# A change to a kernel

A Trainium2 kernel in raw Bass. Each change is traced through the code before it is run; then its result is given, and at the end why.

## The inputs

From the reference program:

~~~python
kernel_name = 'mk_conv_preact_d2_conv_nchw128_r4_fb5ca2'
~~~

The reference program's inputs, by name, type and shape:

~~~text
x: float32 [2, 32, 64, 64]
L0_conv_offset_w: float32 [8, 32, 3, 3]
L0_conv_offset_b: float32 [8]
L0_conv_weight_w: float32 [4, 32, 3, 3]
L0_conv_weight_b: float32 [4]
L0_conv_proj_w: float32 [32, 32, 1, 1]
L0_conv_bn_gamma: float32 [32]
L0_conv_bn_beta: float32 [32]
L1_conv_w_p: float32 [18, 32, 3, 3]
L1_conv_b_p: float32 [18]
L1_conv_w_m: float32 [9, 32, 3, 3]
L1_conv_b_m: float32 [9]
L1_conv_w_conv: float32 [32, 32, 3, 3]
~~~

## The kernel

This version passes the check below. Parts that the changes do not touch are left out, as marked.

~~~python
from contextlib import ExitStack
from itertools import zip_longest
import concourse.bass as bass
from concourse import mybir
ALU = mybir.AluOpType
ACT = mybir.ActivationFunctionType
F32 = mybir.dt.float32
I32 = mybir.dt.int32
U32 = mybir.dt.uint32
AX_X = mybir.AxisListType.X
P = 128
B, C, H, W = 2, 32, 64, 64
HW = H * W
CORNERS = P // C
WP = W + 2
FLAT = (H + 2) * WP
TT = 4
GPIX = TT * P
GROWS = GPIX // W
GB = HW // GPIX
NG = B * GB
XPARTS = 2
PT = 34
TAB = P * PT
CHUNKS = [range(a, min(a + TT, PT)) for a in range(0, PT, TT)]
PCHUNKS = [range(a, min(a + 16, PT)) for a in range(0, PT, 16)]
S_OF = (4, 9)
HI_OF = (W - 1, W + 1)
BASE_OF = (WP + 1, 0)
REACH = 2
SIDE = 2 * REACH + 1
WIN = SIDE * SIDE
MARGIN = P
GT = 5
DT = 9 - GT
REACH1 = 5
WROWS = 2 * REACH1 + 2
# ... lines 38 to 43 left out
def build(nc, x, conv_w0, conv_w1, bias0, bias1, grid0, grid1, grid2, rows, steps, steps1, columns,
          spread, w4, wd, gamma, beta, ident,
          fold_proj, out):
    with ExitStack() as ctx:
        def sb(name, shape, dt=F32):
            return ctx.enter_context(nc.sbuf_tensor(name, shape, dt))
        def psum(name, shape):
            return ctx.enter_context(nc.psum_tensor(name, shape, F32))
        def sem(name):
            return ctx.enter_context(nc.semaphore(name))
        table = [[nc.dram_tensor(f"table{l}{b}", [TAB, P], F32, kind="Internal").ap() for b in range(B)]
                 for l in range(2)]
        positions = nc.dram_tensor("positions", [MARGIN + TAB + MARGIN, C], F32, kind="Internal").ap()
        raw = sb("raw", [P, B, HW])
        xn = sb("xn", [P, B, FLAT])
        y0 = sb("y0", [P, NG, GPIX])
# ... lines 60 to 65 left out
        step1 = sb("step1", [P, WROWS])
# ... lines 67 to 71 left out
        idn = sb("idn", [P, P])
# ... lines 73 to 77 left out
        trow = sb("trow", [P, PT, P])
# ... lines 79 to 86 left out
        idx = sb("idx", [P, 2, TT * 9], U32)
# ... lines 88 to 97 left out
        far1 = sb("far1", [P, 1])
        far_top = sb("far_top", [1, 1])
        far_flag = sb("far_flag", [1, 1], I32)
        off1 = sb("off1", [P, NG])
        off1_top = sb("off1_top", [P, 1])
# ... lines 103 to 113 stand in the diff
        window = [shared[:, t * WIN * C:(t + 1) * WIN * C] for t in range(TT)]
        wprod = [shared[:, (TT + k) * WIN * C:(TT + k + 1) * WIN * C] for k in range(2)]
        sampT = shared[:, 0:9 * GPIX].rearrange("p (s n) -> p s n", s=9)
        samples = [shared[:, 0:(GT + 1) * GPIX].rearrange("p (s n) -> p s n", s=GT + 1),
                   sb("samples1", [P, GT + 1, GPIX])[:]]
        chat = [shared[:, (GT + 1) * GPIX:(GT + 3) * GPIX].rearrange("p (k n) -> p k n", k=2),
                prow[:].rearrange("p t c -> p (t c)")[:, 0:2 * GPIX].rearrange("p (k n) -> p k n", k=2)]
        xcol = [y0[:, b * GB:(b + 1) * GB, :].rearrange("p a n -> p (a n)")[:, 0:XROWS * C] for b in range(B)]
# ... lines 122 to 128 left out
        ps_x = [psum(f"ps_x{k}", [P, GPIX]) for k in range(2)] + [ps_later[:, GPIX:2 * GPIX]]
# ... lines 130 to 137 left out
        dve_step = sem("dve_step")
# ... lines 139 to 154 left out
        index = sem("index")
        arrived = [[sem(f"arrived{l}{t}") for t in range(TT)] for l in range(2)]
        used = sem("used")
# ... lines 158 to 171 left out
        xcol_clear = sem("xcol_clear")
        xcol_in = [sem(f"xcol_in{b}") for b in range(B)]
        spread_mm = sem("spread_mm")
        spread_read = sem("spread_read")
        chat_abs = sem("chat_abs")
# ... lines 177 to 184 stand in the diff
        off_known = sem("off_known")
        trans = sem("trans")
        trans_copied = sem("trans_copied")
        out_mm = sem("out_mm")
        out_copied = sem("out_copied")
        stored = [sem(f"stored{k}") for k in range(2)]
        again = {k: sem(f"again_{k}") for k in (
            "ready", "tab_mm", "tab_copied", "tab_out", "conv_raw", "conv_sb", "conv_mm", "conv_read", "logit",
            "gate", "index", "used", "summed", "turned", "ysumT_copied", "y_mm", "y_copied", "step", "taken", "turning")}
        again_arrived = [sem(f"again_arrived{t}") for t in range(TT)]
        anew = {k: sem(f"anew_{k}") for k in (
            "ready", "conv_raw", "conv_sb", "conv_mm", "conv_read", "logit", "gate", "index", "used", "trans",
            "trans_copied", "out_mm", "out_copied", "stored", "step", "taken")}
        anew_arrived = [sem(f"anew_arrived{t}") for t in range(TT)]
        block = ctx.enter_context(nc.Block())
        EARLY = [(idn[:], ident), (wconv[0][:], conv_w0), (bias[0][:], bias0), (grid[0][:], grid0),
# ... lines 201 to 204 left out
        LATER += [(dst[64 * g:64 * (g + 1), :], src) for g in range(2) for dst, src in ((gam, gamma), (bet, beta))]
# ... lines 206 to 217 left out
        SLOT = {(k, i): 2 * k + i % 2 for k, i in ORDER}
# ... lines 219 to 230 left out
        def table_view(tab, chunk):
            return tab.rearrange("(p t) w -> p t w", p=P)[:, chunk.start:chunk.stop, :]
# ... lines 233 to 244 left out
        def _(sp):
# ... lines 246 to 251 left out
            for dst, src in LATER:
                sp.dma_start(dst, src).then_inc(later_in, 16)
            def send(tab, rows_of, chunks, n0, copied, done):
                for c, chunk in enumerate(chunks):
                    sp.wait_ge(copied, n0 + c + 1)
                    sp.dma_start(table_view(tab, chunk), rows_of[:, chunk.start:chunk.stop, :]).then_inc(done, 16)
            def load_columns(b):
                sp.wait_ge(tab_out[f"1{b}"], 16 * len(CHUNKS))
                sp.wait_ge(xcol_clear, b + 1)
                for h in range(2):
                    src = bass.AP(table[1][b].tensor, (WP + 1) * P, [[P, W], [WP * P, H], [1, C]])
                    dst = xcol[b][W * h:W * (h + 1), (XTOP + 1) * C:(XTOP + 1 + H) * C]
                    sp.dma_start(dst.rearrange("p (r c) -> p r c", c=C), src).then_inc(xcol_in[b], 16)
            send(table[0][0], trow, CHUNKS, 0, tab_copied, tab_out["00"])
# ... lines 266 to 271 left out
            for n in range(GB * TT):
# ... lines 273 to 275 left out
                for h in range(P // W):
                    i = n * (P // W) + h
                    first = MARGIN + (1 - REACH) * WP + i + 1 - REACH
                    src = bass.AP(positions.tensor, first * C, [[WP * C, W], [WP * C, SIDE], [1, SIDE * C]])
                    sp.dma_start(window[t][W * h:W * (h + 1), :].rearrange("p (y n) -> p y n", y=SIDE),
                                 src).then_inc(win_in[t], 16)
            with sp.If(is_far(sp)):
                send(table[0][1], trow, CHUNKS, 0, again["tab_copied"], again["tab_out"])
            send(table[1][0], trow, CHUNKS, len(CHUNKS) + len(PCHUNKS), tab_copied, tab_out["10"])
# ... lines 285 to 290 left out
            for g, rows in ROWS_IN.items():
                send(table[1][1], trow, [CHUNKS[c] for c in rows], 2 * len(CHUNKS) + len(PCHUNKS) + rows[0],
# ... lines 293 to 302 left out
            with sp.If(is_off(sp)):
                for b in range(B):
                    with sp.Fori(0, GB) as i:
                        sp.wait_ge(anew["out_copied"], b * GB + i + 1)
                        sp.dma_start(out[b].rearrange("c h w -> c (h w)")[:, bass.ds(i * GPIX, GPIX)],
                                     fin_anew).then_inc(anew["stored"], 16)
                sp.wait_ge(anew["stored"], 16 * NG)
        @block.gpsimd
        def _(pool):
            def normalise(l, b):
                pool.wait_ge(affine, AFFINE[l, b])
                for g, r0, r1 in SHARES[l, b]["pool"]:
                    nc.gpsimd.tensor_scalar(shifted_view(b, g, r0, r1), raw_view(b, g, r0, r1),
# ... lines 316 to 325 stand in the diff
            nc.gpsimd.memset(xn[:, 1, :], 0.0).then_inc(pads_zero, 1)
            nc.gpsimd.memset(zero[:], 0.0).then_inc(pads_zero, 1)
            pool.wait_ge(pads_zero, 3)
            normalise(0, 0)
            pool.wait_ge(tab_out["00"], 16 * len(CHUNKS))
            with pool.Fori(0, GB // 2) as i:
                for u in range(2):
                    g = 2 * i + u
                    pool.wait_ge(index, g + 1)
                    for t in range(TT):
                        pool.wait_ge(used, g * TT + t + 1)
                        pool.sem_inc(slot_taken, 1)
                        gather(table[0][0], 4, u, t, arrived[0][t])
            with pool.If(is_far(pool)):
                pool.wait_ge(again["tab_out"], 16 * len(CHUNKS))
                with pool.Fori(0, GB) as i:
                    pool.wait_ge(again["index"], i + 1)
                    pool.sem_inc(again["taken"], 1)
                    for t in range(TT):
                        gather(table[0][1], 4, 0, t, again_arrived[t])
            def add_layer0(b):
                for k in POOL_ADDS[b]:
# ... lines 348 to 350 left out
                    nc.gpsimd.tensor_tensor(view, view, y0[:, g, :], ALU.add).then_inc(pool_added, 1)
# ... lines 352 to 355 left out
            for b in range(B):
                pool.wait_ge(tab_out[f"1{b}"], 16 * len(CHUNKS))
                with pool.Fori(0, GB // 2) as i:
                    for u in range(2):
                        g = b * GB + 2 * i + u
                        pool.wait_ge(index, GB + g + 1)
                        for t in range(TT):
                            pool.wait_ge(used, (GB + g) * TT + t + 1)
                            pool.sem_inc(slot_taken, 1)
                            gather(table[1][b], GT, u, t, arrived[1][t])
            with pool.If(is_off(pool)):
                for b in range(B):
                    with pool.Fori(0, GB) as i:
# ... lines 369 to 375 stand in the diff
                act.dma_start(dst, src).then_inc(early_in, 16)
            def root(n, col):
                act.wait_ge(gn_var, n)
                nc.scalar.activation(std[:, col:col + 1], mv[:, col, 1:2], ACT.Sqrt).then_inc(gn_std, 1)
            def normalise(l, b, part=slice(None)):
# ... lines 381 to 403 left out
            def exps(slot, n, made, done):
                act.wait_ge(made, n + 1)
                nc.scalar.activation(mod[:, slot, 0:TT * 4], shifted[:, slot, :], ACT.Exp).then_inc(done, 1)
# ... lines 407 to 409 left out
            def copy_y(k, g, folded, n_folded, done):
                act.wait_ge(folded, n_folded)
                nc.scalar.activation(y0[:, bass.ds(g, 1), :].rearrange("p a n -> p (a n)"),
                                     (ps_x[2] if k == 0 else ps_o)[:, :], ACT.Copy).then_inc(done, 1)
# ... lines 414 to 417 left out
            def copy_sums0(k, i):
                if i >= 1:
                    act.wait_ge(y_mm[k], i)
                copy_sums(k, win_summed if k else turned, TT * (i + 1), ps_x[k], ysumT_copied[k])
# ... lines 422 to 426 left out
            copy_rows(trow, P, CHUNKS[:5], 0, tab_mm, tab_copied)
            root(2, 1)
            copy_rows(trow, P, CHUNKS[5:], 5, tab_mm, tab_copied)
# ... lines 430 to 486 left out
            def copy_samples(g, u, t):
                tile = g * TT + t
                for j in range(2):
                    act.wait_ge(trans, tile * 2 + j + 1)
                    nc.scalar.activation(samples[u][:, 3 * j:3 * j + 3, t * P:(t + 1) * P],
                                         ps_x[j][:, 0:3 * P].rearrange("p (k n) -> p k n", k=3),
                                         ACT.Copy).then_inc(trans_copied, 1)
# ... lines 494 to 517 left out
            def group(g, u, more=2, free=None):
                first = isinstance(g, int) and g == 0
# ... lines 520 to 557 left out
            with act.If(is_off(act)):
                act.wait_ge(anew["ready"], 1)
                act.wait_ge(stored[0], 16 * TT * NG // 2)
                for b in range(B):
                    with act.Fori(b * GB, (b + 1) * GB) as g:
                        copy_conv(1, g, 0, anew["conv_raw"], anew["conv_sb"])
                        act.wait_ge(anew["logit"], g + 1)
                        nc.scalar.activation(mod[:, 0, :].rearrange("p (t s) -> p t s", s=9),
                                             coord[:, 0, :].rearrange("p (t n) -> p t n", n=27)[:, :, 18:27],
                                             ACT.Sigmoid).then_inc(anew["gate"], 1)
                        for t in range(TT):
                            for j in range(3):
                                act.wait_ge(anew["trans"], (g * TT + t) * 3 + j + 1)
                                nc.scalar.activation(sampT[:, 3 * j:3 * j + 3, t * P:(t + 1) * P],
                                                     ps_x[j][:, 0:3 * P].rearrange("p (k n) -> p k n", k=3),
                                                     ACT.Copy).then_inc(anew["trans_copied"], 1)
                        act.wait_ge(anew["out_mm"], g + 1)
                        nc.scalar.activation(fin_anew, ps_o[0:C, :], ACT.Copy).then_inc(anew["out_copied"], 1)
        @block.tensor
        def _(pe):
            def normalised(l, b):
                for done, e in ((norm_act, "act"), (norm_dve, "dve"), (norm_pool, "pool")):
                    pe.wait_ge(done, NORM[e][l, b])
            def make_rows(l, b, width, chunks, n0, copied, made, banks=ps_tab):
                for c, chunk in enumerate(chunks):
# ... lines 583 to 585 left out
                    for k, t in enumerate(chunk):
                        dst = banks[n % len(banks)][:, k * width:(k + 1) * width]
                        src = xn[0:width, b, t:t + PT * (P - 1) + 1:PT]
                        last = nc.tensor.transpose(dst, src, idn[0:width, 0:width])
                    last.then_inc(made, 1)
            def convolve(l, b, r, made, blocks=range(4)):
                v = xn[:, b, :].rearrange("p (r c) -> p r c", c=WP)
                for k in blocks:
                    ty, tx = 2 * (k // 2), 2 * (k % 2)
                    last = nc.tensor.matmul(ps_raw[0:3 * S_OF[l], :], wconv[l][:, k, :],
                                            v[:, bass.ds(r + ty, GROWS), tx:tx + W], start=(k == 0), stop=(k == 3))
                if 3 in blocks:
                    last.then_inc(made, 1)
            def turn_conv(l, k, made):
                N = 3 * S_OF[l]
                for t in range(TT):
                    last = nc.tensor.transpose(ps_conv[l][:, t, 0:N], conv_out[k][0:N, t * P:(t + 1) * P],
                                               idn[0:N, 0:N])
                last.then_inc(made, 1)
# ... lines 605 to 616 left out
            def turn_sums(t, ready, n, done):
                pe.wait_ge(ready, n + 1)
                nc.tensor.transpose(ps_x[0][:, t * P:(t + 1) * P], ysum[:, t % 2, :], idn[:]).then_inc(done, 1)
            cuts = list(range(0, WIN * C, P))
            cuts = cuts[:1] + cuts[-1:] + cuts[1:-1]
            def sum_windows(i, t):
                pe.wait_ge(win_used, i * TT + t + 1)
                for q, a in enumerate(cuts):
                    m = min(P, WIN * C - a)
                    last = nc.tensor.matmul(ps_x[1][0:m, t * P:(t + 1) * P], wprod[t % 2][:, a:a + m], idn[:],
                                            start=(q == 0), stop=(q == len(cuts) - 1))
                last.then_inc(win_summed, 1)
# ... lines 629 to 652 left out
            for i in range(GB):
# ... lines 654 to 658 left out
                if i == GB - 1:
                    pe.wait_ge(far_in, 1)
                    nc.tensor.transpose(ps_tab[0][0:1, 0:P], far1[:, 0:1], idn[:]).then_inc(far_turned, 1)
# ... lines 662 to 680 left out
            with pe.If(is_far(pe)):
                pe.wait_ge(again["ready"], 1)
                make_rows(0, 1, P, CHUNKS, 0, again["tab_copied"], again["tab_mm"])
                with pe.Fori(0, GB) as i:
# ... lines 685 to 692 left out
                    nc.tensor.matmul(ps_x[2][:, :], fold[:], ysumT[:, 0, :], start=True,
                                     stop=True).then_inc(again["y_mm"], 1)
            def spread_columns(g, k):
                if 2 * g + k:
                    pe.wait_ge(chat_abs, 2 * g + k)
                if g >= 2:
                    pe.wait_ge(v_mm, TT * DT * (g - 1))
                nc.tensor.matmul(ps_raw[:, :], spr[:, k, :], conv_out[g % 2][:], start=True,
                                 stop=True).then_inc(spread_mm, 1)
            def interpolate(tile, pair):
                g, t = tile // TT, tile % TT
                b, r = g // GB, (g % GB) * GROWS + 2 * t
                if t == 0 and pair == 0:
# ... lines 706 to 708 left out
                if tile:
                    pe.wait_ge(v_read, 2 * tile + pair - 1)
                for h in range(2):
                    top = r + (GT + 2 * pair + h) // 3 - 1
                    nc.tensor.matmul(ps_dense[pair][:, h * GPIX:h * GPIX + WROWS * C],
                                     chat[g % 2][W * h:W * (h + 1), pair, t * P:(t + 1) * P],
# ... lines 715 to 733 stand in the diff
                for s in steps_of:
                    for t in tiles:
                        a, z = t * P, (t + 1) * P
                        if s < GT:
                            w, m = w4sb[:, s, :], samples[g % 2][:, s, a:z]
                        elif s == GT:
                            w, m = wdsb[:], samples[g % 2][:, GT, a:z]
                        else:
                            at = (g % GB) * GPIX
                            w, m = idn[:, 0:C], raw[:, b, at + a:at + z]
                        last = nc.tensor.matmul(bank[C * t:C * (t + 1), 0:P], w, m, start=(s == 0),
                                                stop=(s == GT + 1))
                if GT + 1 in steps_of and tiles.stop == TT:
                    last.then_inc(out_mm, 1)
# ... lines 748 to 765 left out
            for g in range(NG):
# ... lines 767 to 772 left out
                for t in range(TT):
# ... lines 774 to 814 left out
                    if g == NG - 2 and t == 0:
                        pe.wait_ge(off_in, 1)
                        pe.wait_ge(chat_abs, 2 * NG)
                        nc.tensor.transpose(ps_raw[0:1, 0:P], off1_top[:, 0:1], idn[:]).then_inc(off_turned, 1)
# ... lines 819 to 821 left out
                    if g == NG - 1 and t >= 1:
                        convolve_samples(g, ps_raw, range(GT + 2), range(t - 1, t))
            convolve_samples(NG - 1, ps_raw, range(GT + 2), range(TT - 1, TT))
            with pe.If(is_off(pe)):
                for b in range(B):
                    with pe.Fori(b * GB, (b + 1) * GB) as g:
                        pe.wait_ge(anew["ready"], g + 1)
                        convolve(1, b, (g - b * GB) * GROWS, anew["conv_raw"])
                        pe.wait_ge(anew["conv_sb"], g + 1)
                        pe.sem_inc(anew["taken"], 1)
                        turn_conv(1, 0, anew["conv_mm"])
                        for t in range(TT):
                            pe.wait_ge(anew["used"], g * TT + t + 1)
                            for j in range(3):
                                n = (g * TT + t) * 3 + j
                                if t:
                                    pe.wait_ge(anew["trans_copied"], n - 2)
# ... lines 839 to 845 stand in the diff
                            nc.tensor.matmul(ps_o[0:C, :], w4sb[:, s, :], sampT[:, s, :], start=(s == 0), stop=False)
                        nc.tensor.matmul(ps_o[0:C, :], idn[:, 0:C],
                                         raw[:, b, bass.ds((g - b * GB) * GPIX, GPIX)],
                                         start=False, stop=True).then_inc(anew["out_mm"], 1)
        @block.vector
        def _(dve):
# ... lines 852 to 860 left out
            def loop(start, end, steps_each, body):
                first = at["step"]
                with dve.Fori(start, end) as i:
                    lap[0] = (i - start) * steps_each
                    body(i)
                    assert at["step"] == first + steps_each, at["step"] - first
                lap[0] = 0
                at["step"] = first + (end - start) * steps_each
# ... lines 869 to 879 left out
            def aggregate(col):
                a, z = (0, NG) if col == 2 else (col * GB, (col + 1) * GB)
                link(nc.vector.bn_aggr(mv[:, col, :], stats[:, a:z, :]))
                nc.vector.tensor_scalar(mv[:, col, 1:2], mv[:, col, 1:2], BN_EPS if col == 2 else GN_EPS,
                                        None, ALU.add).then_inc(gn_var, 1)
            def normalise(l, b):
                dve.wait_ge(affine, AFFINE[l, b])
                dve.wait_ge(pads_zero, 3)
                for g, r0, r1 in SHARES[l, b]["dve"]:
                    nc.vector.tensor_scalar(shifted_view(b, g, r0, r1), raw_view(b, g, r0, r1),
                                            aff[C * g:C * (g + 1), b, 0:1], aff[C * g:C * (g + 1), b, 1:2],
                                            ALU.mult, ALU.add).then_inc(norm_dve, 1)
            usual = dict(conv_mm=conv_mm, conv_read=conv_read, logit=logit, gate=gate, index=index)
            def coordinates(l, g, slot, n, on, taps=None):
                D = S_OF[l]
                S = taps or (4, GT)[l]
                N = TT * S
                co = coord[:, slot, 0:3 * TT * D].rearrange("p (t n) -> p t n", n=3 * D)
                dve.wait_ge(on["conv_mm"], n + 1)
                if l == 1 and taps is None:
                    nc.vector.tensor_reduce(off1[:, bass.ds(g, 1)], ps_conv[1][:, :, GT:9], mybir.AxisListType.XY,
                                            ALU.max, apply_absolute_value=True)
                nc.vector.tensor_tensor(co, ps_conv[l][:, :, 0:3 * D],
                                        grid[2 if taps else l][:].unsqueeze(1).broadcast_to([P, TT, 3 * D]),
                                        ALU.add).then_inc(on["conv_read"], 1)
                dve.wait_ge(on["conv_read"], n + 1)
                part = co[:, :, D:D + S] if l == 0 else co[:, :, 0:S]
                ins = nc.vector.tensor_tensor(part, part,
                                              rowpos[:, bass.ds(g * TT, TT)].unsqueeze(2).broadcast_to([P, TT, S]),
                                              ALU.add)
# ... lines 910 to 922 left out
            def indices(l, slot, n, on, taps=None):
# ... lines 924 to 930 left out
                nc.vector.tensor_tensor(idx[:, slot, 0:N], rowidx[:, 0:N], fl[:, N:2 * N],
                                        ALU.add).then_inc(on["index"], 1)
# ... lines 933 to 939 left out
            def corner_weights(l, slot, n, on, taps=None):
                S = taps or (4, GT)[l]
# ... lines 942 to 975 left out
            def next_places(g, u, k, made):
                N = TT * GT
# ... lines 978 to 984 left out
                if k == 0:
                    dve.wait_ge(conv_mm, n + 1)
                    nc.vector.tensor_reduce(off1[:, bass.ds(g, 1)], ps_conv[1][:, :, GT:9], mybir.AxisListType.XY,
                                            ALU.max, apply_absolute_value=True)
                elif k == 1:
                    nc.vector.tensor_tensor(co, ps_conv[1][:, :, 0:3 * D],
                                            grid[1][:].unsqueeze(1).broadcast_to([P, TT, 3 * D]),
                                            ALU.add).then_inc(conv_read, 1)
                elif k == 2:
                    dve.wait_ge(conv_read, n + 1)
                    part = co[:, :, 0:GT]
                    nc.vector.tensor_tensor(part, part,
                                            rowpos[:, bass.ds(g * TT, TT)].unsqueeze(2).broadcast_to([P, TT, GT]),
                                            ALU.add).then_inc(logit, 1)
                elif k == 3:
                    dve.wait_ge(logit, n + 1)
                    made["pos"] = mark(nc.vector.tensor_scalar(
                        po.rearrange("p (r t s) -> p r t s", r=2, t=TT),
                        co[:, :, 0:2 * D].rearrange("p t (r s) -> p r t s", r=2)[:, :, :, 0:GT],
                        0.0, float(HI_OF[1]), ALU.max, ALU.min))
                elif k == 4:
                    made["dist"] = mark(nc.vector.tensor_tensor(
                        rdist[:].rearrange("p (t s) w -> p t s w", t=TT),
                        co[:, :, GT:9].unsqueeze(3).broadcast_to([P, TT, DT, WROWS]),
                        step1[:].unsqueeze(1).unsqueeze(1).broadcast_to([P, TT, DT, WROWS]), ALU.subtract))
# ... lines 1010 to 1019 left out
                elif k == 8:
                    dve.wait_ge(chain[0], made["dist"])
                    made["dist"] = mark(nc.vector.tensor_scalar(dist, dist, 1.0, 0.0, ALU.add, ALU.max))
# ... lines 1023 to 1028 left out
                elif k == 11:
                    dve.wait_ge(index, GB + g)
                    made["row"] = mark(nc.vector.tensor_scalar(rowidx[:, 0:N], fl[:, 0:N], float(WP),
                                                               float(BASE_OF[1]), ALU.mult, ALU.add))
                elif k == 12:
                    dve.wait_ge(chain[0], made["frac"])
                    made["frac"] = mark(nc.vector.tensor_scalar(fr[:, :, 0], fr[:, :, 1], -1.0, 1.0,
                                                                ALU.mult, ALU.add))
                elif k == 13:
                    dve.wait_ge(gate, n + 1)
                    dve.wait_ge(chain[0], made["frac"])
# ... lines 1040 to 1052 stand in the diff
                elif k == 16:
                    dve.wait_ge(used, (GB + g) * TT)
                    dve.wait_ge(chain[0], made["frac"])
                    made["wgt"] = mark(nc.vector.tensor_tensor(
                        wgt[:, u, 0:4 * N].rearrange("p (n y x) -> p n y x", y=2, x=2),
                        fr[:, 0:N, :].unsqueeze(3).broadcast_to([P, N, 2, 2]),
                        fr[:, N:2 * N, :].unsqueeze(2).broadcast_to([P, N, 2, 2]), ALU.mult))
                elif k == 19:
                    dve.wait_ge(chain[0], made["wgt"])
# ... lines 1062 to 1095 stand in the diff
                co = coord[:, slot, 0:3 * N].rearrange("p (t n) -> p t n", n=12)
                if k == 0:
                    dve.wait_ge(conv_mm, n + 1)
                    nc.vector.tensor_tensor(co, ps_conv[0][:, :, 0:12],
                                            grid[0][:].unsqueeze(1).broadcast_to([P, TT, 12]),
                                            ALU.add).then_inc(conv_read, 1)
                elif k == 1:
                    dve.wait_ge(conv_read, n + 1)
                    made["co"] = mark(nc.vector.tensor_tensor(
                        co[:, :, 4:8], co[:, :, 4:8],
                        rowpos[:, g * TT:(g + 1) * TT].unsqueeze(2).broadcast_to([P, TT, 4]), ALU.add))
                elif k == 2:
                    made["top"] = mark(nc.vector.tensor_reduce(sf[:, 0, :], co[:, :, 8:12], AX_X, ALU.max))
                elif k == 3:
                    dve.wait_ge(chain[0], made["top"])
                    nc.vector.tensor_tensor(shifted[:, slot, :].rearrange("p (t s) -> p t s", s=4), co[:, :, 8:12],
# ... lines 1112 to 1119 left out
            def next_softmax(i, kind, k, slot, sf, dst, made):
                m = mod[:, slot, 0:4 * TT].rearrange("p (t s) -> p t s", s=4)
                if k == 11:
                    dve.wait_ge(gate, AT[kind, i] + 1)
                    made["soft"] = mark(nc.vector.tensor_reduce(sf[:, 1, :], m, AX_X, ALU.add))
# ... lines 1125 to 1132 left out
            def next_gather_places(i, k, made):
# ... lines 1134 to 1151 left out
                elif k == 9:
                    dve.wait_ge(index, i)
                    made["row"] = mark(nc.vector.tensor_scalar(rowidx[:, 0:N], fl[:, 0:N], float(WP),
                                                               float(BASE_OF[0]), ALU.mult, ALU.add))
                elif k == 10:
                    dve.wait_ge(chain[0], made["frac"])
                    made["frac"] = mark(nc.vector.tensor_scalar(fr[:, :, 0], fr[:, :, 1], -1.0, 1.0,
                                                                ALU.mult, ALU.add))
# ... lines 1160 to 1168 left out
                elif k == 15:
                    dve.wait_ge(chain[0], made["row"])
                    nc.vector.tensor_tensor(idx[:, u, 0:N], rowidx[:, 0:N], fl[:, N:2 * N],
                                            ALU.add).then_inc(index, 1)
                elif k == 16:
                    dve.wait_ge(used, TT * i)
# ... lines 1175 to 1179 left out
            def next_window_weights(i, k, made):
# ... lines 1181 to 1184 left out
                slot = SLOT[1, i]
                if k <= 4:
                    next_logits(i, 1, k, slot, po, wsoft, made)
# ... lines 1188 to 1209 left out
                elif k == 10:
                    dve.wait_ge(chain[0], made["hat"])
                    made["hat"] = mark(nc.vector.tensor_scalar(hat[:], hat[:], 1.0, 0.0, ALU.add, ALU.max))
                elif k <= 13:
                    next_softmax(i, 1, k, slot, wsoft, own, made)
# ... lines 1215 to 1224 left out
                elif k == 16:
# ... lines 1226 to 1228 left out
                    made["wwgt"] = mark(nc.vector.tensor_reduce(
                        wwgt[:, i % 2], hats[:].rearrange("p (t s) y x -> p t (y x) s", s=4), AX_X, ALU.add))
            def weigh_windows(i, t):
                n = i * TT + t
                dve.wait_ge(win_in[t], 32 * (i + 1))
                if n >= 2:
                    dve.wait_ge(win_summed, n - 1)
                nc.vector.tensor_tensor(wprod[t % 2].rearrange("p (n c) -> p n c", c=C),
# ... lines 1237 to 1247 stand in the diff
                nc.vector.tensor_reduce(ysum[:, t % 2, :], prod[:, t % 2, 0:4 * P].rearrange("p (s n) -> p n s", n=P),
                                        AX_X, ALU.add).then_inc(done, 1)
            def y_statistics(k, i):
                dve.wait_ge(y_copied[k], i + 1)
                nc.vector.bn_stats(stats[:, k * GB + i, :], y0[:, k * GB + i, :]).then_inc(y_stats, 1)
            nc.vector.memset(far[:], 0.0).then_inc(used, TT)
            for b in range(B):
                for k in range(GB):
                    if k % (GB // XPARTS) == 0:
                        dve.wait_ge(x_in[b][k // (GB // XPARTS)], 16 * CORNERS)
                    last = nc.vector.bn_stats(stats[:, b * GB + k, :], raw[:, b, k * GPIX:(k + 1) * GPIX])
                link(last)
# ... lines 1260 to 1270 left out
            def weigh_tile(i, t):
                weigh(4, t, i % 2, arrived[0][t], 16 * 4 * (i + 1), used)
            def sum_tile(i, t):
                n = i * TT + t
                dve.wait_ge(used, TT + n + 1)
# ... lines 1276 to 1281 left out
            first = {}
            for k in (0, 1, 2, 3, 4, 5, 6, 8, 7):
                next_window_weights(0, k, first)
            for i in range(GB):
                made, wmade = {}, {}
                def between(place):
                    if i == 0:
                        for k in FIRST_STEPS[place]:
                            next_window_weights(0, k, first)
                    for a, z in zip_longest(GATHER_STEPS[place], WINDOW_STEPS[place]):
                        if a is not None and i + 2 < GB:
                            next_gather_places(i + 2, a, made)
                        if z is not None and i + 1 < GB:
                            next_window_weights(i + 1, z, wmade)
# ... lines 1296 to 1299 left out
                for t in range(TT):
                    for jw in windows_in(i, t):
                        weigh_windows(*jw)
                    between(3 * t)
                    weigh_tile(i, t)
                    between(3 * t + 1)
                    sum_tile(i, t)
                    between(3 * t + 2)
# ... lines 1308 to 1311 left out
                for last in (wmade.get("wwgt"), made.get("wgt")):
                    if last:
                        dve.wait_ge(chain[0], last)
# ... lines 1315 to 1318 left out
            with dve.If(is_far(dve)):
# ... lines 1320 to 1323 left out
                def turn(i):
                    places(0, GB + i, 0, i, on)
                    for t in range(TT):
                        weigh(4, t, 0, again_arrived[t], 16 * 4 * (i + 1), again["used"])
                        dve.wait_ge(again["used"], TT * i + t + 1)
# ... lines 1329 to 1342 left out
            def add_layer0(b, groups):
# ... lines 1344 to 1347 left out
                for k in groups:
                    if k in POOL_ADDS[b]:
                        this = (k, pool_added, len(POOL_ADDS[0]) * b + POOL_ADDS[b].index(k) + 1)
                    else:
# ... lines 1352 to 1354 left out
                        this = (k, chain[0], mark(nc.vector.tensor_tensor(view, view, y0[:, g, :], ALU.add)))
# ... lines 1356 to 1361 left out
            def clear_columns(b):
                for r0, r1 in ((0, XTOP + 1), (XTOP + 1 + H, XROWS)):
                    last = nc.vector.memset(xcol[b][:, r0 * C:r1 * C], 0.0)
                last.then_inc(xcol_clear, 1)
# ... lines 1366 to 1378 left out
            def apply_weights(g, u, first=False, more=True, last=False):
                made = {}
                for t in range(TT):
                    between = (lambda k: next_places(g + 2, u, 5 * t + k, made)) if more else (lambda k: None)
                    if not (first and t < 2):
                        dve.wait_ge(trans, (g * TT + t - 1) * 2)
                    weigh(GT, t, u, arrived[1][t], 16 * GT * (g + 1), used)
                    between(0)
                    if t + 1 < TT:
                        weigh_rows(g, t + 1, u, first, between)
                    elif not last:
                        weigh_rows(g + 1, 0, 1 - u, False, between)
# ... lines 1391 to 1401 left out
            for u in range(2):
                apply_weights(NG - 2 + u, u, more=False, last=u == 1)
# ... lines 1404 to 1410 left out
            with dve.If(is_off(dve)):
                chain[0], at["step"] = anew["step"], 0
                on = {k: anew[k] for k in usual}
                dve.wait_ge(out_copied, NG)
                nc.vector.memset(soft[:, 0, :], 0.0).then_inc(anew["ready"], 1)
                def turn(g):
                    places(1, g, 0, g, on, 9)
# ... lines 1418 to 1424 stand in the diff
                loop(0, NG, 9, turn)
_OUT = ((B, C, H, W), 'float32')
def _lay_out(inputs):
    import numpy as np
    f = {k: np.asarray(v) for k, v in inputs.items()}
# ... lines 1430 to 1452 left out
    grid1[:, GT:9] = REACH1 + (p // W)[:, None]
    columns = np.stack([np.ones(GPIX), np.arange(GPIX) % W]).astype(np.float32)
    spread = np.zeros((29, 2, P), np.float32)
    for d in range(DT):
        q = slice(W * (d % 2), W * (d % 2) + W)
        spread[9 + GT + d, d // 2, q] = 1.0
        spread[28, d // 2, q] = 1.0
        spread[27, d // 2, q] = (GT + d) % 3 - (1 + np.arange(W))
    wd = f["L1_conv_w_conv"].reshape(C, C, 9)[:, :, GT:].transpose(2, 1, 0).reshape(DT * C, C)
    steps1 = np.broadcast_to(np.arange(WROWS, dtype=np.float32), (P, WROWS))
# ... lines 1463 to 1488 left out
~~~

## The check

Each version is built for the chip and then run in the instruction-level simulator with its race detector on. The run must end, and the outputs must be finite and agree with the reference within bounds. A version can fail by a data race, a semaphore race, a deadlock, NaN or inf, wrong values, a read of memory that it has not written, or a refusal by the build. The simulator fills memory that was never written with NaN and refuses most reads of bytes that still belong to an earlier tile. The race detector takes semaphore waits and drains, with what follows from them, as order. Queue order serves between TensorE's matmuls and transposes, except in the row-tile case below; on another engine it does not order a compute instruction's write after an earlier compute instruction's read, whatever the distance. It also counts as data races, when nothing orders them, two engines on one PSUM bank and 32-partition quadrant, reads included; two matmuls from different row tiles of one tiling mode into one bank and quadrant; and two Pool instructions in which different Q7 cores both read or both write the same 16 partitions, the cores being counted from each operand's start partition. A wait on an engine's compute instruction covers its earlier compute instructions. Most reads of SBUF or PSUM bytes last written under another tensor's name are refused, padding included.

## Change 1, to the kernel above

~~~diff
--- before.py
+++ after.py
@@ -103,11 +103,12 @@
         off1_flag = sb("off1_flag", [1, 1], I32)
         rhat = sb("rhat", [P, 2, TT * DT, WROWS])
         rdist = sb("rdist", [P, TT * DT, WROWS])
-        vsum = sb("vsum", [P, 2, DT * C])
-        got_all = sb("got", [P, TT, 9 * P])
+        got_all = sb("got", [P, TT, GT * P])
         got = [got_all[:, t, :] for t in range(TT)]
-        vprod = got_all[:, 0:DT, GT * P:GT * P + WROWS * C]
-        prod = sb("prod", [P, 2, 9 * P])
+        vprod = sb("vprod", [P, 2, WROWS, DT * C])
+        prod = sb("prod", [P, 2, GT * P])
+        anew_got = y0[:].rearrange("p g n -> p (g n)")[:, 0:TT * 9 * P].rearrange("p (t n) -> p t n", t=TT)
+        anew_prod = trow[:].rearrange("p t w -> p (t w)")[:, 0:2 * 9 * P].rearrange("p (k n) -> p k n", k=2)
         ysum = sb("ysum", [P, 2, P])
         ysumT = sb("ysumT", [P, 2, GPIX])
         shared = sb("shared", [P, (TT + 2) * WIN * C])
@@ -177,8 +178,7 @@
         chat_in = sem("chat_in")
         v_mm = sem("v_mm")
         v_read = sem("v_read")
-        v_summed = sem("v_summed")
-        v_added = sem("v_added")
+        v_turned = sem("v_turned")
         off_in = sem("off_in")
         off_turned = sem("off_turned")
         off_top = sem("off_top")
@@ -316,10 +316,10 @@
                                             aff[C * g:C * (g + 1), b, 0:1], aff[C * g:C * (g + 1), b, 1:2],
                                             ALU.mult, ALU.add).then_inc(norm_pool, 1)
                 pool.wait_ge(norm_pool, NORM["pool"][l, b])
-            def gather(tab, S, slot, t, done):
+            def gather(tab, S, slot, t, done, into=got):
                 for s in range(S):
                     k = t * S + s
-                    pool.indirect_dma_start(got[t][:, s * P:(s + 1) * P], None, tab,
+                    pool.indirect_dma_start(into[t][:, s * P:(s + 1) * P], None, tab,
                                             bass.IndirectOffsetOnAxis(ap=idx[:, slot, k:k + 1], axis=0),
                                             ).then_inc(done, 16)
             nc.gpsimd.memset(xn[:, 0, :], 0.0).then_inc(pads_zero, 1)
@@ -369,7 +369,8 @@
                         pool.wait_ge(anew["index"], b * GB + i + 1)
                         pool.sem_inc(anew["taken"], 1)
                         for t in range(TT):
-                            gather(table[1][b], 9, 0, t, anew_arrived[t])
+                            gather(table[1][b], 9, 0, t, anew_arrived[t],
+                                   [anew_got[:, k, :] for k in range(TT)])
         @block.scalar
         def _(act):
             for dst, src in EARLY:
@@ -715,19 +716,20 @@
                                      xcol[b][W * h:W * (h + 1), top * C:(top + WROWS) * C],
                                      start=True, stop=True).then_inc(v_mm, 1)
             def turn_samples(tile):
-                t = tile % TT
+                t, n = tile % TT, 2 * tile
+                pe.wait_ge(v_read, n + 2)
+                if tile:
+                    pe.wait_ge(trans_copied, n)
+                for r in range(WROWS):
+                    last = nc.tensor.matmul(ps_x[1][:, 2 * P:3 * P], vprod[:, t % 2, r, :], idn[:],
+                                            start=(r == 0), stop=(r == WROWS - 1), is_transpose=True)
+                last.then_inc(v_turned, 1)
                 pe.wait_ge(used, GB * TT + tile + TT + 1)
-                for j in range(2):
-                    n = tile * 2 + j
-                    if n >= 2:
-                        pe.wait_ge(trans_copied, n - 1)
-                    for k in range(3):
-                        s = 3 * j + k
-                        if s == GT:
-                            pe.wait_ge(v_summed, tile + 1)
-                        src = prod[:, t % 2, s * P:(s + 1) * P] if s < GT else vsum[:, t % 2, :]
-                        last = nc.tensor.transpose(ps_x[j][:, k * P:(k + 1) * P], src, idn[:])
-                    last.then_inc(trans, 1)
+                for s in range(GT):
+                    last = nc.tensor.transpose(ps_x[s // 3][:, s % 3 * P:(s % 3 + 1) * P],
+                                               prod[:, t % 2, s * P:(s + 1) * P], idn[:])
+                    if s in (2, GT - 1):
+                        last.then_inc(trans, 1)
             def convolve_samples(g, bank, steps_of, tiles):
                 pe.wait_ge(trans_copied, 2 * (TT * g + tiles.stop))
                 b = g // GB
@@ -839,7 +841,7 @@
                                 for k in range(3):
                                     s = 3 * j + k
                                     last = nc.tensor.transpose(ps_x[j][:, k * P:(k + 1) * P],
-                                                               prod[:, t % 2, s * P:(s + 1) * P], idn[:])
+                                                               anew_prod[:, t % 2, s * P:(s + 1) * P], idn[:])
                                 last.then_inc(anew["trans"], 1)
                         pe.wait_ge(anew["trans_copied"], 3 * TT * (g + 1))
                         for s in range(9):
@@ -1040,13 +1042,14 @@
                     rw = fr[:, 0:N, :].rearrange("p (t s) w -> p t s w", t=TT)
                     made["frac"] = mark(nc.vector.tensor_tensor(
                         rw, rw, own[:, :, 0:GT].unsqueeze(3).broadcast_to([P, TT, GT, 2]), ALU.mult))
-                elif k == 14:
+                elif k == 15:
+                    dve.wait_ge(v_read, 2 * TT * (g - 1))
                     dve.wait_ge(chain[0], made["dist"])
                     made["rhat"] = mark(nc.vector.tensor_tensor(
                         rhat[:, u].rearrange("p (t s) w -> p t s w", t=TT),
                         rdist[:].rearrange("p (t s) w -> p t s w", t=TT),
                         own[:, :, GT:9].unsqueeze(3).broadcast_to([P, TT, DT, WROWS]), ALU.mult))
-                elif k == 15:
+                elif k == 14:
                     dve.wait_ge(chain[0], made["row"])
                     nc.vector.tensor_tensor(idx[:, u, 0:N], rowidx[:, 0:N], fl[:, N:2 * N],
                                             ALU.add).then_inc(index, 1)
@@ -1062,34 +1065,18 @@
                     dve.wait_ge(chain[0], made["rhat"])
             def weigh_rows(g, t, u, first, between=lambda k: None):
                 tile = g * TT + t
-                half, quarter = WROWS // 2 * C, WROWS // 4 * C
                 for pair in range(2):
-                    if pair == 0 and not (first and t == 0):
-                        dve.wait_ge(v_summed, tile)
+                    if pair == 0 and not (first and t < 2):
+                        dve.wait_ge(v_turned, tile - 1)
                     dve.wait_ge(v_mm, tile * DT + 2 * pair + 2)
                     nc.vector.tensor_tensor(
-                        vprod[:, 2 * pair:2 * pair + 2, :].rearrange("p d (w c) -> p d w c", c=C),
+                        vprod[:, t % 2].rearrange("p w (d c) -> p d w c", c=C)[:, 2 * pair:2 * pair + 2],
                         ps_dense[pair][:].rearrange("p (d n) -> p d n", d=2)[:, :, 0:WROWS * C].rearrange(
                             "p d (w c) -> p d w c", c=C),
                         rhat[:, u, t * DT + 2 * pair:t * DT + 2 * pair + 2, :].unsqueeze(3).broadcast_to(
                             [P, 2, WROWS, C]), ALU.mult).then_inc(v_read, 1)
-                    between(1 + pair)
-                dve.wait_ge(v_read, 2 * tile + 2)
-                nc.vector.tensor_tensor(vprod[:, :, 0:half], vprod[:, :, 0:half], vprod[:, :, half:2 * half],
-                                        ALU.add).then_inc(v_added, 1)
-                between(3)
-                dve.wait_ge(v_added, 3 * tile + 1)
-                nc.vector.tensor_tensor(vprod[:, :, 0:quarter], vprod[:, :, 0:quarter],
-                                        vprod[:, :, quarter:2 * quarter], ALU.add).then_inc(v_added, 1)
-                between(4)
-                dve.wait_ge(v_added, 3 * tile + 2)
-                nc.vector.tensor_tensor(vprod[:, :, 0:C], vprod[:, :, 0:C], vprod[:, :, C:2 * C],
-                                        ALU.add).then_inc(v_added, 1)
-                if not (first and t < 2):
-                    dve.wait_ge(trans, 2 * (tile - 1))
-                dve.wait_ge(v_added, 3 * tile + 3)
-                nc.vector.tensor_tensor(vsum[:, t % 2, :].rearrange("p (d c) -> p d c", c=C), vprod[:, :, 0:C],
-                                        vprod[:, :, 2 * C:3 * C], ALU.add).then_inc(v_summed, 1)
+                    between(1 + 2 * pair)
+                    between(2 + 2 * pair)
             def next_logits(i, kind, k, slot, po, sf, made):
                 n, N = AT[kind, i], 4 * TT
                 g = kind * GB + i
@@ -1237,11 +1224,11 @@
                                         window[t].rearrange("p (n c) -> p n c", c=C),
                                         wwgt[:, i % 2, t, :].unsqueeze(2).broadcast_to([P, WIN, C]),
                                         ALU.mult).then_inc(win_used, 1)
-            def weigh(S, t, slot, come, n_come, done):
+            def weigh(S, t, slot, come, n_come, done, came=got_all, into=prod):
                 dve.wait_ge(come, n_come)
                 nc.vector.tensor_tensor(
-                    prod[:, t % 2, 0:S * P].rearrange("p (n c) -> p n c", c=C),
-                    got[t][:, 0:S * P].rearrange("p (n c) -> p n c", c=C),
+                    into[:, t % 2, 0:S * P].rearrange("p (n c) -> p n c", c=C),
+                    came[:, t, 0:S * P].rearrange("p (n c) -> p n c", c=C),
                     wgt[:, slot, 4 * S * t:4 * S * (t + 1)].unsqueeze(2).broadcast_to([P, 4 * S, C]),
                     ALU.mult).then_inc(done, 1)
             def sum_samples(t, done):
@@ -1418,7 +1405,7 @@
                     for t in range(TT):
                         if t >= 2:
                             dve.wait_ge(anew["trans"], (g * TT + t - 1) * 3)
-                        weigh(9, t, 0, anew_arrived[t], 16 * 9 * (g + 1), anew["used"])
+                        weigh(9, t, 0, anew_arrived[t], 16 * 9 * (g + 1), anew["used"], anew_got, anew_prod)
                     dve.wait_ge(anew["out_copied"], g + 1)
                     dve.wait_ge(anew["stored"], 16 * (g + 1))
                     nc.vector.memset(soft[:, 0, :], 0.0).then_inc(anew["ready"], 1)
~~~

### Trace

1. The hunks, in the diff's order.
   - Buffers: `vsum` goes. `got` shrinks to GT*P and `prod` to GT*P. `vprod` becomes its own tensor [P, 2, WROWS, DT*C]. `anew_got` views `y0` and `anew_prod` views `trow`.
   - Semaphores: `v_summed` and `v_added` go, `v_turned` arrives.
   - `gather` takes `into`; the `is_off` path of Pool passes `anew_got`.
   - `turn_samples`: 12 accumulating `is_transpose` matmuls into `ps_x[1][:, 2P:3P]`, then 5 transposes into `ps_x[0]` and `ps_x[1]`.
   - The `is_off` path of the PE reads `anew_prod`.
   - `next_places`: the `rhat` write moves from k 14 to 15 with a `v_read` wait; the `idx` write moves from k 15 to 14.
   - `weigh_rows`: the add tree goes, `vprod` has two slots, `between` is called with 1, 2 after pair 0 and 3, 4 after pair 1.
   - `weigh` takes `came` and `into`; the `is_off` path of DVE passes the new views.

2. Space per partition in bytes. `got` loses 4*4*128*4 = 8192, `prod` loses 2*4*128*4 = 4096, and `vsum` loses 2*128*4 = 1024. `vprod` gains 2*12*128*4 = 12288. The net is -1024, so space closes. `anew_got` takes 4*9*128 = 4608 of `y0`'s 16*512 = 8192 elements; `anew_prod` takes 2304 of 34*128 = 4352. Both fit.

3. Does any reader of the new views find bytes from elsewhere? In the `is_off` branch the gathers write `anew_got` under `y0` and `weigh` waits `anew_arrived[t]` for 16*9*(g+1), nine gathers of 16 each. `anew_prod` is written by `weigh` and read by the PE after `anew["used"]`. The branch begins on DVE with `dve.wait_ge(out_copied, NG)`, past every ordinary product, so the old users of `y0` (as `xcol`) are finished; the stores out of `trow` preceded the `tab_out` waits.

4. Is the new sum right? `vprod[:, t % 2]` is [12, (d c)], and the write takes "p d w c" for d = 2*pair and 2*pair+1. Row r is then [128 partitions, 128 columns d*C+c]. Summing 12 transposes gives element (d c, n), the layout `wdsb` expects, since `wd` is built as (DT*C, C). `start=(r == 0)` clears the bits, the other 11 add. The Trainium skill denies accumulation to transposes of 1- or 2-byte elements; these are 4-byte, and it records that an fp32 transpose sets the bits. What the builder does with an accumulating `is_transpose` is not printed. The later transposes at columns 0 and P of the same bank clear bits, not data, so the finished sum stays.

5. Can the PE overwrite `ps_x` while ACT reads it? Tile 0 has no `trans_copied` wait. Its `v_read` of 2 comes after layer 1's dense products, which depend on the `y0` statistics and so on the layer 0 copies. For tile 1 the wait is `trans_copied` 2; for tile 63, 126, all copies of tiles 0..62. `trans` rises at s == 2 and s == 4, twice a tile, matching `tile * 2 + j + 1`. At the first rise ACT reads `ps_x[0]` while the PE writes `ps_x[1]`: two banks.

6. Slots of `vprod`. For tile 2 the wait is `v_turned` 1, so tile 0 is turned; for tile 63 it is 62, so tile 61 is turned. Tiles 0 and 1 skip the wait and the slots are new. The PE reads after `v_read` 2*tile+2, both pairs. `weigh_rows(tile)` is issued before `weigh(tile)`, and the PE waits for both by `turn_samples(tile)`, so no cycle shows in the printed lines.

7. `rhat` at k 15, group parameter g = g'+2, called from `apply_weights(g', u)` as 5*3+0. `dve.wait_ge(v_read, 2 * TT * (g - 1))` is 8*(g'+1): all pairs of groups 0..g'. The last was issued in `weigh_rows(g', 3)` during t = 2, so the wait is met and orders the write of `rhat[:, u]` after its reads. For g' = 0 the value is 8. The wait on `made["rhat"]` at k 19 still follows.

8. `idx` at k 14: what orders the write against the gathers still using that slot? 14 = 5*2+4, so it is called in iteration t = 2 of `apply_weights(g', u)`, at the last `between(2 + 2 * pair)` of `weigh_rows(g', 3)`. The write covers `idx[:, u, 0:N]` with N = TT*GT = 20. Pool gathers group g' with the same slot: `gather(table[1][b], GT, u, t, arrived[1][t])`, offsets at `k = t * S + s`; tile 3 reads columns 15..19 of `idx[:, u]`.

9. Waits DVE has passed by then: `weigh` for t = 0, 1, 2, hence `arrived[1][0]`, `[1]`, `[2]` at 16*5*(g'+1). The wait on `arrived[1][3]` is in `weigh(GT, 3, ...)`, which comes in iteration t = 3, after this write. Before the change the write stood at k 15, the `between(0)` just after that `weigh`, and was ordered by it.

10. Does another wait imply that gather 3 is complete? Between them stand `v_mm` and `v_turned` (tile 4g'+2, needing `used` of an earlier tile), `v_read`, `index`, `gate`, and `chain[0]`, for `made["row"]` among others. None rests on `arrived[1][3]`. `pool.sem_inc(slot_taken, 1)` stands before each gather and is no completion. Pool's wait before gather 3, `used` of (GB+g')*TT+4, only says that group g'-1 is weighed. For g' = 0: Pool may be issuing the gathers of columns 15..19 while DVE writes the indices of group 2 into columns 0..19. The Trainium skill says only the full semaphore count tells that a DMA has landed, and the engines run independently.

11. Could a left-out line close this? Lines 978 to 984 precede the `k == 0` test and could hold a wait, but none is shown; k 14 itself waits only on `made["row"]`. The same pattern recurs for every group that prepares g'+2, so the gap is met in the first group.

12. Weighing: the accumulating transposes and the views close as far as printed, apart from the builder's unseen treatment of `is_transpose`. The moved `idx` write is unordered with the tile-3 gathers of group g' on every schedule. The forecast is a data race on `idx[:, u, 15:20]` between DVE and Pool's indirect DMA, ranked ahead of any wrong gathered rows it would bring.

Verdict before the run: it fails with a data race (chance of passing: 10 in 100).

### Result

The version failed with a data race.

~~~text
RaceCondition: Single-core race (core 0)
WRITE(idx) without proper synchronization with prior op READ(idx) that updates arrived13 to 16, but this WRITE only waited on arrived13 >= 0.
Prior Instruction I-740 :  PL DMACopy out=[dt.float32@got_set+1920:[[2560, 128], [1, 128]]] in=[dt.float32@table10_set:[[128, 4352], [1, 128]], dt.uint32@idx_set+15:[[72, 128], [1, 1]], R[Pool_last_index_738]] queue=qPoolDynamic mode=Copy oob_is_err=True cce_op=AluOpType.bypass single_packet=False ant_dge_precooked=False  update:S[arrived13]+=16
Current Instruction I-7194 : DVE TensorTensor wait:S[dve_step]>=300 out=[dt.uint32@idx_set:[[72, 128], [1, 20]]] in=[dt.float32@rowidx_set:[[36, 128], [1, 20]], dt.float32@flo_set+20:[[144, 128], [1, 20]]] op=AluOpType.add  update:S[index]++1
~~~

## Trying a fix

Steps 8 to 10 found this: I-740 is the tile-3 gather, reading `idx` from column 15 and raising `arrived13`; I-7194 is the moved k 14 write, waiting only for `dve_step` 300. The write must follow `weigh` of tile 3; k 15 supplies that, beside `rhat`.

~~~diff
--- before.py
+++ after.py
@@ -1050,5 +1050,4 @@
                         rdist[:].rearrange("p (t s) w -> p t s w", t=TT),
                         own[:, :, GT:9].unsqueeze(3).broadcast_to([P, TT, DT, WROWS]), ALU.mult))
-                elif k == 14:
                     dve.wait_ge(chain[0], made["row"])
                     nc.vector.tensor_tensor(idx[:, u, 0:N], rowidx[:, 0:N], fl[:, N:2 * N],
~~~

Without its own branch the `idx` write runs in k 15 behind the `rhat` write, after `weigh` has waited for `arrived[1][3]` at 16*5*(g-1). No count or space changes, and `index` still rises once per group. `rhat` keeps its later place and its `v_read` wait. The remaining risk is a hidden fault, chiefly the builder's handling of accumulating `is_transpose` matmuls or an order that left-out lines decide. Chance of passing: 86 in 100.

The patched version passed the check.

The run confirms that the `idx` write behind `weigh` of tile 3 closes the race, and that accumulating `is_transpose` matmuls build and pass the check; the patched version was not run on a chip. The patch cures the fault. It gives up the earlier place of the `idx` write at k 14, the part of the change at fault, and keeps `rhat` at k 15. The write need not follow `weigh` itself: a wait at k 14 for `arrived[1][3]` at 16*5*(g-1) would order it too (not run).

## Why change 1 failed

The deciding rule is the Trainium skill's (DMA): only the full completion count says a DMA has finished, so reuse of an index slot has to be ordered after the full count of every gather still reading it. Before change 1, `elif k == 15` protected the write: 15 = 5*3 + 0 runs in `between(0)`, after the last tile's wait.

A chip is exposed as well: tile 3 could gather with group 2's rows (not run).

The trace in hindsight. The forecast was right. Steps 8 and 9 decided it, by placing the write in t = 2, before the last gather wait.

Step 10 has two false details. The first is "`v_turned` (tile 4g'+2, needing `used` of an earlier tile)". In `weigh_rows(g', 3)` the wait is for count 4g'+2, which covers tiles up to 4g'+1. For g' = 0 that is count 2, tiles 0 and 1. The second is `v_read` in its list of waits: change 1 deleted the `v_read` wait from `weigh_rows`, and the new one stands at k 15, after the `idx` write, so no printed `v_read` wait lies there. The finding depends on neither.

Step 11 left open whether lines 978 to 984 hold a protecting wait; the message's `arrived13 >= 0` settles that they do not. The builder doubt in step 4 is answered too: the patched version passes with the `is_transpose` lines untouched.

To carry over. When a software-pipelined step that refills an index slot is renumbered, map its new number to the loop trip and list the completion waits already passed there. The refill has to be ordered after the full count of each gather still reading that slot, by its own engine's wait or by a wait on something that itself follows that count.
